# A change to a kernel

A Trainium2 kernel in raw Bass. Each change is traced through the code before it is run; then its result is given, and at the end why.

## The inputs

From the reference program:

~~~python
kernel_name = 'mk_conv_preact_d4_conv_nhwc192_9daa61'
~~~

The reference program's inputs, by name, type and shape:

~~~text
x: float32 [8, 56, 56, 192]
L0_conv_p_w: float32 [576, 192]
L0_conv_p_b: float32 [576]
L0_conv_q_w: float32 [576, 192]
L0_conv_q_b: float32 [576]
L0_conv_v_w: float32 [576, 192]
L0_conv_v_b: float32 [576]
L0_conv_o_w: float32 [192, 576]
L0_conv_o_b: float32 [192]
L0_conv_slope: float32 [1, 576]
L0_conv_t1_w0: float32 [32, 1]
L0_conv_t1_b0: float32 [32]
L0_conv_t1_ws: float32 [3, 32, 32]
L0_conv_t1_bs: float32 [3, 32]
L0_conv_t1_wo: float32 [576, 32]
L0_conv_t1_bo: float32 [576]
L0_conv_t2_w0: float32 [32, 1]
L0_conv_t2_b0: float32 [32]
L0_conv_t2_ws: float32 [3, 32, 32]
L0_conv_t2_bs: float32 [3, 32]
L0_conv_t2_wo: float32 [576, 32]
L0_conv_t2_bo: float32 [576]
L1_conv_p_w: float32 [576, 192]
L1_conv_p_b: float32 [576]
L1_conv_q_w: float32 [576, 192]
L1_conv_q_b: float32 [576]
L1_conv_v_w: float32 [576, 192]
L1_conv_v_b: float32 [576]
L1_conv_o_w: float32 [192, 576]
L1_conv_o_b: float32 [192]
L1_conv_slope: float32 [1, 576]
L1_conv_t1_w0: float32 [32, 1]
L1_conv_t1_b0: float32 [32]
L1_conv_t1_ws: float32 [3, 32, 32]
L1_conv_t1_bs: float32 [3, 32]
L1_conv_t1_wo: float32 [576, 32]
L1_conv_t1_bo: float32 [576]
L1_conv_t2_w0: float32 [32, 1]
L1_conv_t2_b0: float32 [32]
L1_conv_t2_ws: float32 [3, 32, 32]
L1_conv_t2_bs: float32 [3, 32]
L1_conv_t2_wo: float32 [576, 32]
L1_conv_t2_bo: float32 [576]
L2_conv_in_proj_w: float32 [192, 384]
L2_conv_conv_w: float32 [192, 1, 3, 3]
L2_conv_conv_b: float32 [192]
L2_conv_x_proj_w: float32 [4, 192, 44]
L2_conv_dt_w: float32 [4, 12, 192]
L2_conv_dt_b: float32 [4, 192]
L2_conv_A_logs: float32 [4, 192, 16]
L2_conv_Ds: float32 [4, 192]
L2_conv_ln_g: float32 [192]
L2_conv_ln_b: float32 [192]
L2_conv_out_w: float32 [192, 192]
L3_conv_kernel: float32 [7, 12, 16, 16]
~~~

## The kernel

This version passes the check below. Parts that the changes do not touch are left out, as marked.

~~~python
from contextlib import ExitStack
import concourse.bass as bass
from concourse import mybir
F32 = mybir.dt.float32
F32R = mybir.dt.float32r
BF16 = mybir.dt.bfloat16
ALU = mybir.AluOpType
ACT = mybir.ActivationFunctionType
BATCH, SIDE, CH = 8, 56, 192
TOK = SIDE * SIDE
HALF = CH // 2
D1 = 3 * CH
GROUPS = D1 // HALF
CHUNK = 8 * SIDE
NCHUNK = TOK // CHUNK
LAGS = 2 * SIDE
GN_EPS = 1e-5
BANK = 512
REST = 128 - HALF
# ... lines 20 to 22 left out
class Pool:
# ... lines 24 to 27 left out
    def ps(self, name, shape, dt=F32):
        return self.ctx.enter_context(self.nc.psum_tensor(f"{self.tag}.{name}", shape, dt))
    def sem(self, name):
        return self.sems.enter_context(self.nc.semaphore(f"{self.tag}.{name}"))
# ... lines 32 to 36 left out
def toeplitz_taps(nc, sems, tag, mlp, slope, rpe, consts, taps_dram):
    m = Pool(nc, sems, tag)
    with m.ctx:
# ... lines 40 to 46 left out
        decay = m.sb("decay", [HALF, GROUPS, LAGS])
# ... lines 48 to 119 left out
def tno_layer(nc, sems, tag, x_in, x_out, weights, out_w, out_b, tables, consts, taps=None, later=None):
    m = Pool(nc, sems, tag)
    with m.ctx:
# ... lines 123 to 140 left out
        ident = m.sb("ident", [HALF, HALF])
# ... lines 142 to 199 left out
        def steady(eng):
            eng.sem_inc(passed, 1)
# ... lines 202 to 262 left out
        def _(pe):
# ... lines 264 to 267 left out
            with pe.Fori(0, BATCH) as b:
# ... lines 269 to 272 left out
                with pe.Fori(0, GROUPS) as g:
# ... lines 274 to 280 left out
                    def project(kind, t, s, before):
# ... lines 282 to 284 left out
                        for q, (w, k, j) in enumerate(passes):
                            mm = pe.matmul(p_proj[0:HALF, s, 0:CHUNK],
# ... lines 287 to 298 left out
                    rows = qv[:].rearrange("p (h w) -> p h w", w=SIDE)
                    cols = qv[:].rearrange("p (h w) -> p w h", w=SIDE)
                    for n in range(TURNS):
# ... lines 302 to 309 left out
                        for e in range(4):
                            mm = pe.transpose(p_turn[0:SIDE, n % 4, e * HALF:(e + 1) * HALF],
# ... lines 312 to 318 left out
                    for n in range(TOES):
# ... lines 320 to 323 left out
                        for e in range(8):
                            c = 8 * n + e
                            mm = pe.matmul(p_toe[0:SIDE, s, e * SIDE:(e + 1) * SIDE], left[0:64 + SIDE, c, :],
# ... lines 327 to 333 left out
                    def turn_back(t):
# ... lines 335 to 337 left out
                        for e in range(8):
                            mm = pe.transpose(p_back[0:HALF, t % 2, e * SIDE:(e + 1) * SIDE],
                                              xw[:, :, 8 * t + e], ident[0:SIDE, 0:SIDE])
                        mm.then_inc(turn_ready, 1)
                    def share(t):
                        pe.wait_ge(po_done, po0 + (t + 1))
                        for j in range(2):
                            pe.wait_ge(added, added0 + (2 * t + j - 1 if t else 0))
                            pe.matmul(p_out[0:HALF, j, 0:CHUNK], wo[:, j * HALF:(j + 1) * HALF], po[:, t % 2, :],
                                      start=True, stop=True).then_inc(out_ready, 1)
# ... lines 348 to 398 left out
        def _(dve):
# ... lines 400 to 415 left out
            with dve.Fori(0, BATCH) as b:
# ... lines 417 to 446 left out
                for q, (lo, hi) in enumerate(PIECES):
# ... lines 448 to 454 left out
                    for i in range(XTILES):
                        rows = slice(REST * i, REST * (i + 1))
# ... lines 457 to 460 left out
                with dve.Fori(0, GROUPS) as g:
# ... lines 462 to 476 left out
                    def times_p(t):
# ... lines 478 to 480 left out
                        dve.tensor_tensor(po[:, t % 2, :], p_back[0:HALF, t % 2, 0:CHUNK],
                                          p_all[:, t * CHUNK:(t + 1) * CHUNK], ALU.mult).then_inc(po_done, 1)
                    def add_share(t):
                        for j in range(2):
                            dve.wait_ge(out_ready, out0 + (2 * t + j + 1))
                            place = image(j, t * CHUNK, CHUNK)
                            dve.tensor_tensor(place, place, p_out[0:HALF, j, 0:CHUNK], ALU.add).then_inc(added, 1)
# ... lines 488 to 496 left out
def conv_layer(nc, sems, tag, x_in, x_out, taps_w, consts):
    m = Pool(nc, sems, tag)
    PADDED = SIDE + 2
    with m.ctx:
# ... lines 501 to 533 left out
        def steady(eng):
            eng.sem_inc(passed, 1)
# ... lines 536 to 539 left out
        def _(sp):
            sp.sem_inc(x_stored, 16)
# ... lines 542 to 552 left out
        def _(pool):
            def load(b):
                pool.dma_start(slot(x_res, b).rearrange("p a j n -> p (a j) n"),
                               x_in[bass.ds(b, 1)].rearrange("a (j p) n -> p (a j) n", p=HALF)).then_inc(x_loaded, 16)
# ... lines 557 to 563 left out
        def _(pe):
            pe.wait_ge(const_in, 16)
            pe.sem_inc(conv_ready, 1)
# ... lines 567 to 570 left out
            def conv(b, ahead):
                added0 = pe.snap(b * OUTS)
                pe.wait_ge(normed, b * NORMS + NORMS)
                for t in range(NCHUNK):
                    if t == 3 and ahead:
                        stats(b + 1)
                    for j in range(2):
# ... lines 578 to 580 left out
                        for i, (dy, dx) in enumerate(TAPS):
                            for w, rows, q in ([(w_hi, 128, q) for q in range(XTILES)]
                                               + [(w_lo, HALF, q) for q in range(2)]):
                                mm = pe.matmul(p_conv[0:HALF, n % 4, 0:CHUNK],
# ... lines 585 to 589 left out
                        mm.then_inc(conv_ready, 1)
# ... lines 591 to 611 left out
        def _(dve):
            dve.sem_inc(added, 1)
            def stats(b):
# ... lines 615 to 639 left out
                dve.scalar_tensor_tensor(out=shift[:], in0=gs[:, 0:4:2], scalar=-1.0, in1=rstd[:],
                                         op0=ALU.mult, op1=ALU.mult).then_inc(step, 1)
                assert done[0] + 1 == STEPS
            def add(b, ns):
                out0 = dve.snap(b * OUTS + 1) if not isinstance(b, int) else b * OUTS + 1
                dve.wait_ge(normed, b * NORMS + NORMS)
                for n in ns:
# ... lines 647 to 649 left out
                    dve.tensor_tensor(place, place, p_conv[0:HALF, n % 4, 0:CHUNK], ALU.add).then_inc(added, 1)
            def split(b, j):
# ... lines 652 to 660 left out
                if j == 0:
                    for i in range(XTILES):
                        rows = slice(REST * i, REST * (i + 1))
# ... lines 664 to 668 left out
            for j in range(XTILES):
                dve.wait_ge(w_in, 16 * (j + 1))
                hi = w_hi[:, j].rearrange("p i c -> p (i c)")
                dve.tensor_copy(hi, whole[:, 0:W_SIZE]).then_inc(w_split, 1)
                if j < 2:
                    dve.wait_ge(w_split, 2 * j + 1)
                    dve.tensor_tensor(w_lo[:, j].rearrange("p i c -> p (i c)"), whole[0:HALF, 0:W_SIZE],
                                      hi[0:HALF].bitcast(F32), ALU.subtract).then_inc(w_split, 1)
# ... lines 677 to 680 left out
            with dve.Fori(0, BATCH - 1) as b:
                add(b, range(2))
                stats(b + 1)
                add(b, range(2, 5))
                split(b + 1, 0)
                add(b, range(5, 8))
                split(b + 1, 1)
                add(b, range(8, OUTS))
            add(BATCH - 1, range(OUTS))
PAIRS = 4
STATES, DIRS, RANK = 16, 4, 12
LN_EPS = 1e-5
SPAN = 784
# ... lines 694 to 699 stand in the diff
def scan_layer(nc, sems, tag, x_in, x_out, ap, z_dram, consts):
    m = Pool(nc, sems, tag)
    with m.ctx:
        U_SIZE = 16128
        u = m.sb("u", [128, U_SIZE])
        def view(at, *shape, dt=F32):
            n = 1
            for s in shape:
                n *= s
            words = n if dt is F32 else n // 2
            assert at + words <= U_SIZE
            v = u[:, at:at + words]
            if dt is not F32:
                v = v.bitcast(dt)
            if len(shape) == 2:
                return v.rearrange("p (a b) -> p a b", a=shape[0])
            if len(shape) == 3:
                return v.rearrange("p (a b c) -> p a b c", a=shape[0], b=shape[1])
            return v
        xn = view(0, 3, TOK)
        pad = view(3 * TOK, PADDED, PADDED)
        sel_f = u[0:96, 0:3 * STATES * 128].rearrange("p (a b c) -> p a b c", a=3, b=STATES)
        zs = view(U_SIZE - 2 * CHUNK, 2, CHUNK)
        f = view(0, TOK)
        rest = view(TOK, TOK)
# ... lines 725 to 734 stand in the diff
        zc, xr, oc = (view((15 + 6 * i) * CHUNK, 6, CHUNK) for i in range(3))
        xc = m.sb("xc", [128, 3, TOK])
        y = m.sb("y", [128, 3, TOK])
        d = m.sb("d", [128, TOK])
        du = m.sb("du", [128, TOK])
        bs = m.sb("bs", [96, TOK], BF16)
        cs = m.sb("cs", [96, TOK], BF16)
        sel = m.sb("sel", [96, 3, STATES, 128], BF16)
        ln1 = m.sb("ln1", [128, 1])
        state = m.sb("state", [128, STATES])
# ... lines 745 to 747 left out
        nega = m.sb("nega", [128, 3 * DIRS * STATES])
        ident = m.sb("ident", [128, 128])
# ... lines 750 to 754 left out
        mv = m.sb("mv", [128, 3, 2])
        m2 = m.sb("m2", [128, 3])
        gs = m.sb("gs", [128, 6])
        gv = m.sb("gv", [128, 3])
# ... lines 759 to 765 stand in the diff
        made2 = m.sem("made2")
        made = m.sem("made")
        x_loaded = m.sem("x_loaded")
        step = m.sem("step")
# ... lines 770 to 786 left out
        sp_done = m.sem("sp_done")
        d_step = m.sem("d_step")
        b_ready = m.sem("b_ready")
        c_ready = m.sem("c_ready")
# ... lines 791 to 796 stand in the diff
        hc_done = m.sem("hc_done")
        y_ready = m.sem("y_ready")
        y_added = m.sem("y_added")
        fin_in = m.sem("fin_in")
# ... lines 801 to 816 left out
        TILE_N = NSPAN * STATES
        CONSTS = 9
        DPIECES = [(lo, min(lo + 2, NCHUNK)) for lo in range(0, NCHUNK, 2)]
        ND = len(DPIECES)
        assert SPAN <= 2 * CHUNK
        def steady(eng):
            eng.sem_inc(passed, 1)
# ... lines 824 to 830 left out
        def image_parts(dram, pr, place, lo=0, n=TOK):
# ... lines 832 to 837 left out
        def _(sp):
# ... lines 839 to 843 left out
            with sp.Fori(0, PAIRS) as pr:
# ... lines 845 to 854 left out
                for k in range(DIRS):
# ... lines 856 to 864 left out
                    sp.wait_ge(y_ready, it * (3 * TILE_N) + RING)
                    for dst, row in ((bs, 32), (cs, 48)):
                        for e in range(2):
                            for i in range(3):
                                at = 48 * e + 16 * i
                                sp.dma_start(dst[at:at + 16, :],
                                             part[i][64 * e + row:64 * e + row + 16, :]).then_inc(gathered, 16)
                    with sp.Fori(1, 3) as i:
                        load_dt(i)
                sp.wait_ge(y_added, pr * (DIRS * 3 * NSPAN) + DIRS * 3 * NSPAN + 1)
                for s in range(2):
                    sp.wait_ge(z_stored[s], pr * (16 * ZUSES[s]) + 16 * ZUSES[s])
                def load(t):
                    s = t % 2
                    sp.dma_start(zc[:, 3 * s:3 * s + 3, :],
                                 z_dram[bass.ds(pr, 1), :, :, t * CHUNK:(t + 1) * CHUNK]
# ... lines 881 to 891 left out
                    sp.wait_ge(out_done, pr * NCHUNK + t + 2)
                    for place, dst in image_parts(x_out, pr, lambda i: oc[:, 3 * s + i, :], t * CHUNK, CHUNK):
                        sp.dma_start(dst, place).then_inc(x_stored[s], 16)
            for s in range(2):
# ... lines 896 to 902 stand in the diff
                pool.wait_ge(out_done, pr * NCHUNK + 1)
                for s in range(2):
                    pool.wait_ge(x_stored[s], pr * (64 * OUSES[s]) + 64)
                steady(pool)
                pool.memset(pad[:], 0.0).then_inc(bordered, 1)
                with pool.Fori(0, DIRS) as k:
                    it = pool.snap(pr * DIRS + k)
                    split0 = pool.snap(it * SPLITS)
                    for q, (lo, hi) in enumerate(((0, 3), (3, NCHUNK))):
                        span = slice(lo * CHUNK, hi * CHUNK)
                        pool.wait_ge(f_out, it * NCHUNK + hi)
                        steady(pool)
                        pool.tensor_copy(part[0][:, span], f[:, span]).then_inc(split, 1)
                        pool.wait_ge(split, split0 + (4 * q + 1))
                        pool.tensor_tensor(rest[:, span], f[:, span], part[0][:, span], ALU.subtract).then_inc(split, 1)
                        pool.wait_ge(split, split0 + (4 * q + 2))
                        steady(pool)
                        pool.tensor_copy(part[1][:, span], rest[:, span]).then_inc(split, 1)
# ... lines 921 to 937 stand in the diff
            pe.sem_inc(y_ready, RING)
            pe.wait_ge(const_in, 16 * CONSTS)
            pe.wait_ge(made, 1)
            def mix(w, src, out_of, i):
                for q, (w_i, s_i) in enumerate(MIX[i]):
                    mm = pe.matmul(out_of, w[:, w_i, :], src(s_i), start=(q == 0), stop=(q == len(MIX[i]) - 1))
                return mm
            with pe.Fori(0, PAIRS) as pr:
                pe.wait_ge(out_done, pr * NCHUNK + 1)
                pe.wait_ge(step, pr * STEPS + 4)
                for i in range(3):
                    mm = mix(w_gn, lambda s: mv[:, s, :], ps[:, 7, 2 * i:2 * i + 2], i)
                mm.then_inc(gn_ready, 1)
                pe.wait_ge(normed, pr * 3 + 3)
                out0 = pe.snap(pr * MIXES)
                for n in range(MIXES):
# ... lines 954 to 957 left out
                    mix(w_ssm if q < NCHUNK else w_z, lambda s: xn[:, s, t * CHUNK:(t + 1) * CHUNK],
                        ps[:, n % 4, 0:CHUNK], i).then_inc(mix_ready, 1)
                for k in range(DIRS):
# ... lines 961 to 963 left out
                    for t in range(NCHUNK):
                        if t >= 2:
                            pe.wait_ge(f_out, it * NCHUNK + (t - 1))
                        for i in range(3):
                            mm = pe.matmul(ps[:, t % 2, 0:CHUNK], w_x[:, i, :],
                                           scan_view(xc[:, i, :], k)[:, 8 * t:8 * t + 8, :],
                                           start=(i == 0), stop=(i == 2))
                        mm.then_inc(f_ready, 1)
                    pe.wait_ge(f_out, it * NCHUNK + NCHUNK)
                    steady(pe)
                    with pe.Fori(0, 3) as i:
                        ti = pe.snap(it * 3 + i)
                        sp0 = pe.snap(ti * (4 * ND))
                        pe.wait_ge(wdt_in, ti * 16 + 16)
                        for t in range(NCHUNK):
                            if t >= 4 and t % 2 == 0:
                                pe.wait_ge(sp_done, sp0 + (3 * (t // 2 - 2) + 2))
                            pe.matmul(ps[:, t % 4, 0:CHUNK], w_dt[:], f[:, t * CHUNK:(t + 1) * CHUNK],
                                      start=True, stop=True).then_inc(dt_ready, 1)
# ... lines 983 to 1034 stand in the diff
                    if t == 1:
                        pe.wait_ge(dev_done, c0 + 1)
                    elif t >= 2:
                        pe.wait_ge(out_done, c0 + t)
                    for i in range(3):
                        mm = mix(w_ln, lambda s: y[:, s, t * CHUNK:(t + 1) * CHUNK], ps[:, i, 0:CHUNK], i)
                    mm.then_inc(mean_ready, 1)
# ... lines 1042 to 1044 left out
                    mix(w_ln, lambda s: squ[:, s, :], ps[:, 6, 0:CHUNK], 2).then_inc(var_ready, 1)
                def spread_inv(t):
# ... lines 1047 to 1049 left out
                    for i in range(3):
                        mm = pe.matmul(ps[:, 3 + i, 0:CHUNK], w_spread[:, i, :], rs[:, t % 2, :], start=True, stop=True)
                    mm.then_inc(inv_ready, 1)
                moments(0)
                spread_inv(0)
                for t in range(NCHUNK):
# ... lines 1056 to 1059 left out
                    for i in range(3):
                        mm = mix(w_out, lambda s: dev[:, 3 * (t % 2) + s, :], ps[:, i, 0:CHUNK], i)
                    mm.then_inc(share_ready, 1)
                    if t + 1 < NCHUNK:
                        spread_inv(t + 1)
# ... lines 1065 to 1070 stand in the diff
            act.activation(ln1[:], ln1[:], ACT.Ln).then_inc(exp_made, 1)
            act.wait_ge(made, 1)
            with act.Fori(0, PAIRS) as pr:
                act.wait_ge(step, pr * STEPS + 9)
                act.activation(rstd[:], gv[:], ACT.Sqrt).then_inc(rstd_done, 1)
# ... lines 1076 to 1079 left out
                for n in range(MIXES):
                    i, q = n // (2 * NCHUNK), n % (2 * NCHUNK)
                    t = q % NCHUNK
                    if q >= NCHUNK:
# ... lines 1084 to 1087 left out
                        act.activation(zs[:, zi % 2, :], ps[:, n % 4, 0:CHUNK], ACT.Silu).then_inc(mix_out, 1)
                    else:
# ... lines 1090 to 1094 left out
                        act.copy(pad[:, 1 + 8 * t:9 + 8 * t, 1:1 + SIDE],
                                 ps[:, n % 4, 0:CHUNK].rearrange("p (h w) -> p h w", w=SIDE)).then_inc(mix_out, 1)
                silu_xc(2)
                for k in range(DIRS):
                    it = act.snap(pr * DIRS + k)
                    for t in range(NCHUNK):
                        act.wait_ge(f_ready, it * NCHUNK + (t + 1))
                        act.copy(f[:, t * CHUNK:(t + 1) * CHUNK], ps[:, t % 2, 0:CHUNK]).then_inc(f_out, 1)
                    with act.Fori(0, 3) as i:
                        ti = act.snap(it * 3 + i)
                        sp0 = act.snap(ti * (4 * ND))
                        dt0 = act.snap(ti * NCHUNK + 1)
                        d0 = act.snap(ti * (5 * ND))
                        bias = dtb[:, bass.ds(i * DIRS + k, 1)]
                        for h in range(2):
                            act.wait_ge(z_stored[h], (pr + 1) * (16 * ZUSES[h]))
                        steady(act)
                        for q, (lo, hi) in enumerate(DPIECES):
                            x = ps[:, lo % 4:lo % 4 + hi - lo, 0:CHUNK]
                            d_q, e_q = (v[:, lo * CHUNK:hi * CHUNK].rearrange("p (a n) -> p a n", a=hi - lo)
                                        for v in (d, du))
                            act.wait_ge(dt_ready, dt0 + hi)
                            steady(act)
# ... lines 1118 to 1120 left out
                            act.activation(e_q, e_q, ACT.Exp, scale=-1.0).then_inc(sp_done, 1)
                        for q, (lo, hi) in enumerate(DPIECES):
                            act.wait_ge(d_step, d0 + (3 * q + 1))
                            if q >= 2:
                                act.wait_ge(d_step, d0 + (3 * ND + max(2 * (q - 2), 1)))
# ... lines 1126 to 1149 stand in the diff
                for t in range(NCHUNK):
                    part_of = slice(3 * (t % 2), 3 * (t % 2) + 3)
                    act.wait_ge(dev_done, c0 + (t + 1))
                    if t >= 1:
# ... lines 1154 to 1158 left out
        def _(dve):
            dve.sem_inc(tap_done, 1)
            dve.sem_inc(scanned, RING)
            dve.sem_inc(y_added, 1)
            dve.sem_inc(out_done, 1)
            dve.sem_inc(x_stored[0], 64)
            dve.sem_inc(x_stored[1], 64)
            dve.wait_ge(const_in, 16 * CONSTS)
            dve.memset(ln1[:], 1.0).then_inc(made2, 1)
            dve.tensor_copy(sel[:], sel_f).then_inc(made2, 1)
            dve.tensor_tensor(dsum[:], vec[:, :, V_D], vec[:, :, V_D + 1], ALU.add).then_inc(made2, 1)
            for q in (2, 3):
                dve.wait_ge(made2, q + 1)
                dve.tensor_tensor(dsum[:], dsum[:], vec[:, :, V_D + q], ALU.add).then_inc(made2, 1)
            dve.tensor_tensor(dtb[:].rearrange("p (i k) -> p i k", i=3), vec[:, :, V_DT:V_A],
                              vec[:, :, V_DT:V_A], ALU.add).then_inc(made2, 1)
            dve.wait_ge(exp_made, 2)
            dve.tensor_scalar(nega[:].rearrange("p (i n) -> p i n", i=3), vec[:, :, V_A:V_END], -1.0, None,
                              ALU.mult).then_inc(made2, 1)
            dve.wait_ge(made2, 7)
            dve.sem_inc(made, 1)
            with dve.Fori(0, PAIRS) as pr:
# ... lines 1181 to 1207 left out
                for i in range(3):
                    dve.tensor_scalar(xn[:, i, :], xn[:, i, :], rstd[:, i:i + 1], shift[:, i:i + 1],
                                      ALU.mult, ALU.add).then_inc(normed, 1)
                tap0 = dve.snap(pr * (3 * TAPS9) + 1)
                for i in range(3):
                    dve.wait_ge(mix_out, pr * MIXES + (2 * NCHUNK * i + NCHUNK + 1))
                    acc = xc[:, i, :].rearrange("p (h w) -> p h w", w=SIDE)
                    for q in range(TAPS9):
# ... lines 1216 to 1220 left out
                        else:
                            dve.wait_ge(tap_done, tap0 + (TAPS9 * i + q))
                            dve.scalar_tensor_tensor(out=acc, in0=src, scalar=w, in1=acc, op0=ALU.mult,
                                                     op1=ALU.add).then_inc(tap_done, 1)
                for i in range(3):
                    dve.wait_ge(xc_done, pr * 3 + (i + 1))
                    dve.tensor_scalar(y[:, i, :], xc[:, i, :], dsum[:, i:i + 1], None, ALU.mult).then_inc(y_init, 1)
                for k in range(DIRS):
# ... lines 1229 to 1231 left out
                    with dve.Fori(0, 3) as i:
                        ti = dve.snap(it * 3 + i)
# ... lines 1234 to 1236 left out
                        for q, (lo, hi) in enumerate(DPIECES):
                            span = slice(lo * CHUNK, hi * CHUNK)
                            dve.wait_ge(sp_done, sp0 + (3 * q + 3))
                            dve.tensor_scalar(one_e[:, span], du[:, span], 1.0, None, ALU.add).then_inc(d_step, 1)
                            dve.wait_ge(d_step, d0 + (3 * q + 1))
                            dve.scalar_tensor_tensor(out=du[:, span], in0=one_e[:, span], scalar=-1.0,
                                                     in1=du[:, span], op0=ALU.add, op1=ALU.subtract).then_inc(d_step, 1)
                            dve.wait_ge(d_step, d0 + (3 * q + 2))
                            dve.tensor_tensor(d[:, span], d[:, span], du[:, span], ALU.subtract).then_inc(d_step, 1)
                        def times_u(q):
                            dve.wait_ge(d_step, d0 + (3 * ND + max(2 * q, 1)))
                            lo, hi = DPIECES[q]
                            span = slice(lo * CHUNK, hi * CHUNK)
                            du_q, d_q = (v[:, span].rearrange("p (a b) -> p a b", b=SIDE) for v in (du, d))
                            rows = slice(8 * lo, 8 * hi)
                            if k % 2:
                                du_q, d_q, rows = du_q[:, ::-1, ::-1], d_q[:, ::-1, ::-1], slice(SIDE - 8 * hi, SIDE - 8 * lo)
                            dve.tensor_tensor(du_q, d_q, u_k[:, rows, :], ALU.mult).then_inc(d_step, 1)
                        for q, (lo, hi) in enumerate(DPIECES):
                            span = slice(lo * CHUNK, hi * CHUNK)
                            dve.wait_ge(sp_done, sp0 + (3 * ND + q + 1))
                            if q == 0:
                                dve.wait_ge(d_step, d0 + 3 * ND)
                            dve.scalar_tensor_tensor(out=d[:, span], in0=t_ln[:, q % 2, 0:(hi - lo) * CHUNK], scalar=ln1[:],
                                                     in1=d[:, span], op0=ALU.subtract, op1=ALU.add)\
                               .then_inc(d_step, 1)
                            if q >= 1:
                                times_u(q - 1)
                        times_u(ND - 1)
                        dve.wait_ge(d_step, d0 + 5 * ND)
                        dve.wait_ge(kept, ti * TILE_N + STATES)
                        steady(dve)
# ... lines 1269 to 1277 stand in the diff
                            rows = SPAN // SIDE
                            total = ps[:, 6:8, 0:HSPAN].rearrange("p a (r w) -> p a r w", w=SIDE)
                            row = c * rows
                            if k % 2:
                                total, row = total[:, ::-1, ::-1, ::-1], c * -rows + (SIDE - rows)
# ... lines 1283 to 1302 stand in the diff
                        scan_span(NSPAN - 1, False, True)
                        add_y(NSPAN - 1)
                dve.wait_ge(y_added, (pr + 1) * (DIRS * 3 * NSPAN) + 1)
                c0 = dve.snap(pr * NCHUNK)
# ... lines 1307 to 1310 left out
                def deviate(t):
                    dve.wait_ge(mean_ready, c0 + (t + 1))
                    dve.tensor_tensor(dev[:, half(t), :], y[:, :, t * CHUNK:(t + 1) * CHUNK], ps[:, 0:3, 0:CHUNK],
                                      ALU.subtract).then_inc(dev_done, 1)
                def invert(t):
                    dve.wait_ge(var_ready, c0 + (t + 1))
                    dve.tensor_scalar(rs[:, t % 2, :], ps[:, 6, 0:CHUNK], LN_EPS, None, ALU.add)\
# ... lines 1318 to 1322 left out
                for t in range(NCHUNK):
                    dv = dev[:, half(t), :]
                    dve.wait_ge(inv_ready, c0 + (t + 1))
                    dve.tensor_tensor(dv, dv, ps[:, 3:6, 0:CHUNK], ALU.mult).then_inc(gate_step, 1)
# ... lines 1327 to 1329 left out
                    for i in range(3):
                        dve.tensor_scalar(dv[:, i, :], dv[:, i, :], vec[:, i, V_G:V_G + 1], vec[:, i, V_B:V_B + 1],
                                          ALU.mult, ALU.add).then_inc(gate_step, 1)
                    dve.wait_ge(gate_step, gate0 + (GATES * t + 4))
                    dve.wait_ge(fin_in, pr * (80 * NCHUNK) + 80 * (t + 1))
                    dve.tensor_tensor(dv, dv, zc[:, half(t), :], ALU.mult).then_inc(gate_step, 1)
# ... lines 1336 to 1339 left out
                    dve.tensor_tensor(oc[:, half(t), :], xr[:, half(t), :], ps[:, 0:3, 0:CHUNK],
                                      ALU.add).then_inc(out_done, 1)
def host_layout(arrays):
# ... lines 1343 to 1373 left out
    mult = (k[:, None] + sign[:, None] * k[None, :]) % 6 + 6 * (s[:, None] ^ s[None, :])
# ... lines 1375 to 1400 left out
    spread = np.zeros((128, 3, 128), np.float32)
# ... lines 1402 to 1417 left out
    sel = np.zeros((2, 3, STATES, 3, STATES, 128), np.float32)
# ... lines 1419 to 1442 left out
        scan_layer(nc, sems, "L2", x2, x3, ap, z, consts)
# ... lines 1444 to 1456 left out
~~~

## The check

Each version is built for the chip and then run in the instruction-level simulator with its race detector on. The run must end, and the outputs must be finite and agree with the reference within bounds. A version can fail by a data race, a semaphore race, a deadlock, NaN or inf, wrong values, a read of memory that it has not written, or a refusal by the build. The simulator fills memory that was never written with NaN and refuses most reads of bytes that still belong to an earlier tile.

## Change 1, to the kernel above

~~~diff
--- before.py
+++ after.py
@@ -694,6 +694,19 @@
 HSPAN = SPAN // 2
 RING = 4
 NSPAN = TOK // SPAN
+POOLED = (3, 7, 11, 15)
+LEAD = 4
+ITEMS = STATES + len(POOLED)
+def pooled(n):
+    return n % STATES in POOLED
+def pooled_before(n):
+    return n // STATES * len(POOLED) + sum(p < n % STATES for p in POOLED)
+def vector_before(n):
+    return n - pooled_before(n)
+def item_of_c(n):
+    return pooled_before(n + LEAD) + n
+def item_of_b(n):
+    return item_of_c(n - LEAD) + 1
 PADDED = SIDE + 2
 MIX = [[(0, 0), (1, 2)], [(0, 1), (2, 2)], [(3, 0), (4, 1), (5, 2)]]
 V_CONV, V_CB, V_G, V_B, V_D, V_DT, V_A, V_END = 0, 9, 10, 11, 12, 16, 20, 84
@@ -725,10 +738,12 @@
         part = [view(2 * TOK + i * TOK // 2, TOK, dt=BF16) for i in range(3)]
         one_e = view(7 * TOK // 2, TOK)
         t_ln = view(9 * TOK // 2, 2, 2 * CHUNK)
+        bb = view(TOK, SPAN)
+        db_pool = view(TOK + SPAN, SPAN)
         hs = view(TOK + RING * SPAN, RING, SPAN)
         hc = view(TOK + 2 * RING * SPAN, RING, SPAN)
         da = view(TOK + 3 * RING * SPAN, 2, SPAN)
-        cb = view(TOK + (3 * RING + 2) * SPAN, 2, SPAN)
+        cb = [view(TOK + at * SPAN, SPAN) for at in (2, 3, 3 * RING + 2, 3 * RING + 3)]
         dev = view(0, 6, CHUNK)
         squ = view(6 * CHUNK, 3, CHUNK)
         rs = view(9 * CHUNK, 2, CHUNK)
@@ -759,7 +774,7 @@
         rstd = m.sb("rstd", [128, 3])
         shift = m.sb("shift", [128, 3])
         ps = m.ps("ps", [128, 8, BANK])
-        db = [ps[:, 2 * r:2 * r + 2, :].rearrange("p a n -> p (a n)")[:, 0:SPAN] for r in range(2)]
+        duo = [ps[:, 2 * r:2 * r + 2, :].rearrange("p a n -> p (a n)")[:, 0:SPAN] for r in range(2)]
         passed = m.sem("passed")
         const_in = m.sem("const_in")
         exp_made = m.sem("exp_made")
@@ -791,6 +806,7 @@
         c_out = m.sem("c_out")
         a_ready = m.sem("a_ready")
         b_done = m.sem("b_done")
+        pool_b = m.sem("pool_b")
         zeroed = m.sem("zeroed")
         scanned = m.sem("scanned")
         kept = m.sem("kept")
@@ -896,7 +912,6 @@
                 sp.wait_ge(x_stored[s], 64 * OUSES[s] * PAIRS + 64)
         @block.gpsimd
         def _(pool):
-            pool.sem_inc(kept, STATES)
             pool.sem_inc(hc_done, RING)
             pool.wait_ge(made, 1)
             with pool.Fori(0, PAIRS) as pr:
@@ -921,17 +936,31 @@
                         pool.wait_ge(split, split0 + (4 * q + 3))
                         pool.tensor_tensor(part[2][:, span], rest[:, span], part[1][:, span], ALU.subtract)\
                             .then_inc(split, 1)
-                    with pool.Fori(0, 3 * NSPAN) as c:
-                        n0 = pool.snap((it * (3 * NSPAN) + c) * STATES)
-                        for n in range(STATES):
-                            r = n % RING
-                            pool.wait_ge(scanned, n0 + (n + 1 + RING))
+                    with pool.Fori(0, 3) as i:
+                        ti = pool.snap(it * 3 + i)
+                        def times_b(c, n, i0):
+                            pool.wait_ge(c_out, i0 + (item_of_b(n) + 1))
                             steady(pool)
-                            pool.tensor_copy(state[:, n:n + 1], hs[:, r, SPAN - 1:SPAN]).then_inc(kept, 1)
-                            pool.wait_ge(c_out, n0 + (n + 1))
-                            pool.wait_ge(y_ready, n0 + (n + 1))
-                            pool.tensor_tensor(hc[:, r, :], hs[:, r, :], cb[:, n % 2, :], ALU.mult)\
-                                .then_inc(hc_done, 1)
+                            pool.tensor_tensor(db_pool, bb, du[:, bass.ds((c + n // STATES) * SPAN, SPAN)], ALU.mult)\
+                                .then_inc(pool_b, 1)
+                        def times_c_span(c, last):
+                            n0 = pool.snap((ti * NSPAN + c) * STATES)
+                            i0 = pool.snap((ti * NSPAN + c) * ITEMS)
+                            for n in range(STATES):
+                                pool.wait_ge(scanned, n0 + (n + 1 + RING))
+                                pool.wait_ge(c_out, i0 + (item_of_c(n) + 1))
+                                pool.wait_ge(y_ready, n0 + (n + 1))
+                                pool.tensor_tensor(hc[:, n % RING, :], hs[:, n % RING, :], cb[n % RING], ALU.mult)\
+                                    .then_inc(hc_done, 1)
+                                if pooled(n + LEAD) and (n + LEAD < STATES or not last):
+                                    times_b(c, n + LEAD, i0)
+                        pool.wait_ge(d_step, ti * (5 * ND) + 5 * ND)
+                        for n in POOLED:
+                            if n < LEAD:
+                                times_b(0, n, pool.snap(ti * (NSPAN * ITEMS)))
+                        with pool.Fori(0, NSPAN - 1) as c:
+                            times_c_span(c, False)
+                        times_c_span(NSPAN - 1, True)
         @block.tensor
         def _(pe):
             pe.sem_inc(dt_ready, 1)
@@ -983,52 +1012,65 @@
                         pe.wait_ge(sp_done, sp0 + 3 * ND)
                         pe.wait_ge(gathered, it * GATHER + GATHER)
                         steady(pe)
+                        def spread(rows, c, n, at, lo, hi):
+                            start = (c + n // STATES) * SPAN + lo
+                            return pe.matmul(at, sel[:, bass.ds(i, 1), n % STATES, :].rearrange("p a m -> p (a m)"),
+                                             rows[:, bass.ds(start, hi - lo)], start=True, stop=True)
                         def b_row(c, n, n0):
+                            if pooled(n):
+                                return
                             if n >= 2:
                                 pe.wait_ge(scanned, n0 + (n - 1 + RING))
                                 steady(pe)
-                            at = (c + n // STATES) * SPAN
-                            for lo, hi in ((0, BANK), (BANK, SPAN)):
-                                mm = pe.matmul(db[n % 2][:, lo:hi],
-                                               sel[:, bass.ds(i, 1), n % STATES, :].rearrange("p a m -> p (a m)"),
-                                               bs[:, bass.ds(at + lo, hi - lo)], start=True, stop=True)
-                            mm.then_inc(b_ready, 1)
-                        def c_row(c, n, n0):
-                            if n >= 1:
-                                pe.wait_ge(c_out, n0 + n)
+                            spread(bs, c, n, duo[n % 2][:, 0:BANK], 0, BANK)
+                            spread(bs, c, n, duo[n % 2][:, BANK:SPAN], BANK, SPAN).then_inc(b_ready, 1)
+                        def row_item(rows, c, n, i0, item):
+                            if item:
+                                pe.wait_ge(c_out, i0 + item)
                                 steady(pe)
-                            at = (c + n // STATES) * SPAN
+                            spread(rows, c, n, ps[:, 4, 0:HSPAN], 0, HSPAN)
+                            spread(rows, c, n, ps[:, 5, 0:HSPAN], HSPAN, SPAN).then_inc(c_ready, 1)
+                        def c_row(c, n, i0, last):
+                            row_item(cs, c, n, i0, item_of_c(n))
+                            if pooled(n + LEAD) and (n + LEAD < STATES or not last):
+                                row_item(bs, c, n + LEAD, i0, item_of_b(n + LEAD))
+                        def share(n, n0, y0):
+                            pe.wait_ge(hc_done, n0 + (n + 1 + RING))
+                            if n == 0:
+                                pe.wait_ge(y_added, y0 + 1)
                             for h in range(2):
-                                mm = pe.matmul(ps[:, 4 + h, 0:HSPAN],
-                                               sel[:, bass.ds(i, 1), n % STATES, :].rearrange("p a m -> p (a m)"),
-                                               cs[:, bass.ds(at + h * HSPAN, HSPAN)], start=True, stop=True)
-                            mm.then_inc(c_ready, 1)
-                        def sum_span(c, last):
+                                mm = pe.matmul(ps[:, 6 + h, 0:HSPAN], ident[:],
+                                               hc[:, n % RING, h * HSPAN:(h + 1) * HSPAN],
+                                               start=(n % STATES == 0), stop=(n % STATES == STATES - 1))
+                            mm.then_inc(y_ready, 1)
+                        LAG = 3
+                        def sum_span(c, first, last):
                             n0 = pe.snap((ti * NSPAN + c) * STATES)
-                            def share(n):
-                                pe.wait_ge(hc_done, n0 + (n + 1 + RING))
-                                if n == 0:
-                                    pe.wait_ge(y_added, ti * NSPAN + c + 1)
-                                for h in range(2):
-                                    mm = pe.matmul(ps[:, 6 + h, 0:HSPAN], ident[:],
-                                                   hc[:, n % RING, h * HSPAN:(h + 1) * HSPAN],
-                                                   start=(n == 0), stop=(n == STATES - 1))
-                                mm.then_inc(y_ready, 1)
+                            i0 = pe.snap((ti * NSPAN + c) * ITEMS)
+                            y0 = pe.snap(ti * NSPAN + c)
                             for n in range(STATES):
+                                if n + 2 < STATES or not last:
+                                    b_row(c, n + 2, n0)
+                                if n >= LAG or not first:
+                                    share(n - LAG, n0, y0)
                                 if n + 3 < STATES or not last:
-                                    b_row(c, n + 3, n0)
-                                if n + 2 < STATES or not last:
-                                    c_row(c, n + 2, n0)
-                                share(n)
+                                    c_row(c, n + 3, i0, last)
+                            if last:
+                                for n in range(STATES - LAG, STATES):
+                                    share(n, n0, y0)
                         first = pe.snap(ti * TILE_N)
+                        i0 = pe.snap(ti * (NSPAN * ITEMS))
                         b_row(0, 0, first)
-                        c_row(0, 0, first)
                         b_row(0, 1, first)
-                        b_row(0, 2, first)
-                        c_row(0, 1, first)
-                        with pe.Fori(0, NSPAN - 1) as c:
-                            sum_span(c, False)
-                        sum_span(NSPAN - 1, True)
+                        for n in POOLED:
+                            if n < LEAD:
+                                row_item(bs, 0, n, i0, item_of_b(n))
+                        for n in range(3):
+                            c_row(0, n, i0, False)
+                        sum_span(0, True, False)
+                        with pe.Fori(1, NSPAN - 1) as c:
+                            sum_span(c, False, False)
+                        sum_span(NSPAN - 1, False, True)
                 pe.wait_ge(y_added, (pr + 1) * (DIRS * 3 * NSPAN) + 1)
                 c0 = pe.snap(pr * NCHUNK)
                 def moments(t):
@@ -1065,6 +1107,7 @@
         @block.scalar
         def _(act):
             act.sem_inc(mix_out, 1)
+            act.sem_inc(kept, STATES)
             act.wait_ge(const_in, 16 * CONSTS)
             act.activation(vec[:, :, V_A:V_END], vec[:, :, V_A:V_END], ACT.Exp).then_inc(exp_made, 1)
             act.wait_ge(made2, 1)
@@ -1126,24 +1169,52 @@
                             act.activation(t_ln[:, q % 2, 0:(hi - lo) * CHUNK], one_e[:, lo * CHUNK:hi * CHUNK], ACT.Ln)\
                                .then_inc(sp_done, 1)
                         def decay(c, n, n0):
-                            act.wait_ge(scanned, n0 + (n + 3))
-                            steady(act)
-                            act.activation(da[:, n % 2, :], d[:, bass.ds((c + n // STATES) * SPAN, SPAN)], ACT.Exp,
+                            if n >= 2:
+                                act.wait_ge(scanned, n0 + (n - 1 + RING))
+                                steady(act)
+                            act.activation(duo[n % 2] if pooled(n) else da[:, n % 2, :],
+                                           d[:, bass.ds((c + n // STATES) * SPAN, SPAN)], ACT.Exp,
                                            scale=nega[:, bass.ds(i * (DIRS * STATES) + (k * STATES + n % STATES), 1)])\
                                .then_inc(a_ready, 1)
+                        def copy_row(out):
+                            act.copy(out.rearrange("p (a n) -> p a n", a=2), ps[:, 4:6, 0:HSPAN]).then_inc(c_out, 1)
+                        def copy_b(n, i0, q0):
+                            act.wait_ge(c_ready, i0 + (item_of_b(n) + 1))
+                            if pooled_before(n):
+                                act.wait_ge(pool_b, q0 + pooled_before(n))
+                            copy_row(bb)
+                        def copy_c(n, n0, i0, q0, last):
+                            act.wait_ge(c_ready, i0 + (item_of_c(n) + 1))
+                            act.wait_ge(hc_done, n0 + (n + 1))
+                            copy_row(cb[n % RING])
+                            if pooled(n + LEAD) and (n + LEAD < STATES or not last):
+                                copy_b(n + LEAD, i0, q0)
                         def decay_span(c, last):
                             n0 = act.snap((ti * NSPAN + c) * STATES)
+                            i0 = act.snap((ti * NSPAN + c) * ITEMS)
+                            q0 = act.snap((ti * NSPAN + c) * len(POOLED))
                             for n in range(STATES):
-                                if n + 1 < STATES or not last:
-                                    decay(c, n + 1, n0)
-                                act.wait_ge(c_ready, n0 + (n + 1))
-                                act.wait_ge(hc_done, n0 + (n + 3))
-                                act.copy(cb[:, n % 2, :].rearrange("p (a n) -> p a n", a=2),
-                                         ps[:, 4:6, 0:HSPAN]).then_inc(c_out, 1)
+                                if n + 2 < STATES or not last:
+                                    decay(c, n + 2, n0)
+                                else:
+                                    act.wait_ge(scanned, n0 + (n + 1 + RING))
+                                    steady(act)
+                                act.copy(state[:, n:n + 1], hs[:, n % RING, SPAN - 1:SPAN]).then_inc(kept, 1)
+                                if n + 2 < STATES or not last:
+                                    copy_c(n + 2, n0, i0, q0, last)
                         act.wait_ge(d_step, d0 + (3 * ND + 1))
                         act.wait_ge(sp_done, sp0 + 4 * ND)
-                        decay(0, 0, act.snap(ti * (NSPAN * STATES)))
+                        first = act.snap(ti * (NSPAN * STATES))
+                        i0 = act.snap(ti * (NSPAN * ITEMS))
+                        q0 = act.snap(ti * (NSPAN * len(POOLED)))
+                        decay(0, 0, first)
                         act.wait_ge(d_step, d0 + 5 * ND)
+                        decay(0, 1, first)
+                        for n in POOLED:
+                            if n < LEAD:
+                                copy_b(n, i0, q0)
+                        for n in range(2):
+                            copy_c(n, first, i0, q0, False)
                         for c in range(NSPAN):
                             decay_span(c, c == NSPAN - 1)
                 c0 = act.snap(pr * NCHUNK)
@@ -1269,9 +1340,11 @@
                         dve.memset(state[:], 0.0).then_inc(zeroed, 1)
                         dve.wait_ge(zeroed, ti + 1)
                         steady(dve)
-                        def times_b(c, n, n0):
-                            dve.wait_ge(b_ready, n0 + (n + 1))
-                            dve.tensor_tensor(db[n % 2], db[n % 2],
+                        def times_b(c, n, v0):
+                            if pooled(n):
+                                return
+                            dve.wait_ge(b_ready, v0 + (vector_before(n) + 1))
+                            dve.tensor_tensor(duo[n % 2], duo[n % 2],
                                               du[:, bass.ds((c + n // STATES) * SPAN, SPAN)], ALU.mult).then_inc(b_done, 1)
                         def add_y(c):
                             dve.wait_ge(y_ready, ti * TILE_N + (c * STATES + (STATES + RING)))
@@ -1283,20 +1356,32 @@
                             place = image_view(tile(y, i), k)[:, bass.ds(row, rows), :]\
                                 .rearrange("p (a r) w -> p a r w", a=2)
                             dve.tensor_tensor(place, place, total, ALU.add).then_inc(y_added, 1)
+                        def scan(n, n0, v0, q0):
+                            dve.wait_ge(a_ready, n0 + (n + 1))
+                            if pooled(n):
+                                dve.wait_ge(pool_b, q0 + (pooled_before(n) + 1))
+                            else:
+                                dve.wait_ge(b_done, v0 + (vector_before(n) + 1))
+                            dve.wait_ge(kept, n0 + (n + 1 + STATES - RING))
+                            dve.wait_ge(hc_done, n0 + (n + 1))
+                            a, b = (duo[n % 2], db_pool) if pooled(n) else (da[:, n % 2, :], duo[n % 2])
+                            dve.tensor_tensor_scan(hs[:, n % RING, :], a, b, state[:, n:n + 1],
+                                                   ALU.mult, ALU.add).then_inc(scanned, 1)
                         def scan_span(c, first, last):
                             n0 = dve.snap((ti * NSPAN + c) * STATES)
-                            for n in range(STATES):
-                                if n + 1 < STATES or not last:
-                                    times_b(c, n + 1, n0)
-                                dve.wait_ge(a_ready, n0 + (n + 1))
-                                dve.wait_ge(b_done, n0 + (n + 1))
-                                dve.wait_ge(kept, n0 + (n + 1))
-                                dve.wait_ge(hc_done, n0 + (n + 1))
-                                dve.tensor_tensor_scan(hs[:, n % RING, :], da[:, n % 2, :], db[n % 2],
-                                                       state[:, n:n + 1], ALU.mult, ALU.add).then_inc(scanned, 1)
-                                if n == 1 and not first:
+                            v0 = dve.snap((ti * NSPAN + c) * vector_before(STATES))
+                            q0 = dve.snap((ti * NSPAN + c) * pooled_before(STATES))
+                            for n in range(0, STATES, 2):
+                                scan(n, n0, v0, q0)
+                                scan(n + 1, n0, v0, q0)
+                                if n == 2 and not first:
                                     add_y(c - 1)
-                        times_b(0, 0, dve.snap(ti * TILE_N))
+                                if n + 2 < STATES or not last:
+                                    times_b(c, n + 2, v0)
+                                    times_b(c, n + 3, v0)
+                        v0 = dve.snap(ti * (NSPAN * vector_before(STATES)))
+                        times_b(0, 0, v0)
+                        times_b(0, 1, v0)
                         scan_span(0, True, False)
                         with dve.Fori(1, NSPAN - 1) as c:
                             scan_span(c, False, False)
~~~

### Trace

1. Hunks in order.
- Constants: POOLED = (3,7,11,15), LEAD 4, ITEMS 20 and the counting helpers.
- Views of u: new bb and db_pool, and cb becomes four slots.
- `db` becomes `duo` (PSUM banks 0-1 and 2-3).
- New semaphore pool_b.
- GpSimd loses the state copy and the initial `kept` increment. It gains `times_b` for pooled n.
- TensorE: pooled B rows go through banks 4 and 5 as items, and shares lag by 3.
- ScalarE: gains the initial `kept`, the state copy, bb copies, and decay into duo for pooled n.
- VectorE: scans in pairs, with new wait counts and add_y after scan 3.

2. Do the item numbers agree? item_of_b(3) = pooled_before(3)-1+1 = 0. C rows 0, 1, 2 are items 1, 2, 3; c3 = 1+3 = 4; b7 = 5; c4 = 2+4 = 6; c15 = 4+15 = 19; b19 = 20, which is item 0 of the next span. c16 = 5+16 = 21. In the last span b19 is skipped by `n + LEAD < STATES or not last` on TensorE, ScalarE and GpSimd alike. The total is 1+20+20+20+19 = 80 = 4*20 per ti, so the next i0 holds.

3. Addresses in u, in words (TOK 3136, SPAN 784): bb 3136-3920, db_pool 3920-4704, cb[0] and cb[1] 4704-6272, hs 6272-9408, hc 9408-12544, da 12544-14112, cb[2] and cb[3] 14112-15680. The end is below 16128. bb, db_pool, cb[0] and cb[1] lie on `rest`. At the start of a k, can ScalarE write bb while GpSimd still reads rest? TensorE's item 0 follows `pe.wait_ge(gathered, ...)`, and the gather reads part[2], the last split's output; its own wait on split stands in left-out lines. At the next k, GpSimd waits f_out. ScalarE gives that only after waiting for every scan, so db_pool is free.

4. Are the slots guarded? Scan n waits hc_done n0+n+1. With 4 initial increments this means product n-4 is done. It waits kept n0+n+13; with 16 initial increments, copies through n-4 are done. Both readers of hs[n%4] are therefore covered. cb[n%4] is rewritten after hc_done n0+n+1, which is product n-4. bb for n=7 waits pool_b q0+1, which is product 3. db_pool for 7 is written after GpSimd's own product hc(3), which waited scan 3. state[n] in the next span needs a copy made 16 places back, well inside n-4.

5. PSUM. decay(3) writes duo[1] (banks 2 and 3) after scanned n0+2+4, so scan 1 is finished. TensorE skips b_row(3), and b_row(5) waits n0+4+4, which is scan 3. For pooled n the scan takes a from PSUM and b from SBUF; otherwise it is the reverse. That is one PSUM tensor input either way, as the Trainium skill's PSUM page requires. GpSimd's operands bb, du and db_pool are all SBUF. ScalarE's duo output is fp32. Banks 4 and 5 are refilled only after c_out reaches the item, and 6 and 7 restart after y_added.

6. Does the order deadlock? TensorE trip 0: b_row(2) needs scan 0, c3 needs c2 copied in ScalarE trip 0, and b7 needs c3 copied in ScalarE trip 1, after scan 1. Scan 1 uses b_row(1), issued in the prologue. Trip 2 issues b_row(4) after scan 2, then share(-1), then c5 after c4 is copied, which needs hc(0). VectorE does scans 2 and 3, then add_y(c-1) needs share(-1), already issued by TensorE trip 2. Trip 3: b_row(5) after scan 3, then share(0) after add_y. Middle trip 8: b_row(10) needs scan 8; share(5); c11 needs c10; b15 needs c11 copied after scan 9, and scan 9 uses b_row(9) from trip 7. Last span: shares 10, 11, 12 in trips 13-15, then 13, 14, 15; over the whole tile y_ready gains 64. No cycle appears.

7. The state copy moved engines. What did its old place order? Before, GpSimd copied state[n] ahead of the product hc(n). Hence hc_done, then y_ready, then y_added also covered that hs read. Now ScalarE reads hs by `act.copy(state[:, n:n + 1], hs[:, n % RING, SPAN - 1:SPAN])`, signalled only on `kept`. Inside a tile the scan's kept wait covers it, and VectorE's memset waits `kept, ti * TILE_N + STATES`.

8. What about the end of a pair? SyncE waits `y_added, pr * (DIRS * 3 * NSPAN) + DIRS * 3 * NSPAN + 1`, then z_stored, which concerns the earlier z stores. It then loads zc. zc starts at 15*448 = 6720 and ends at 9408, on top of hs. The last elements of hs slots 0 to 3 are words 7055, 7839, 8623 and 9407, all within zc. load(0) writes 6720-8064 and load(1) writes 8064-9408.

9. Is ScalarE's read ordered before these loads through another semaphore? In the last span, trip 13 does the state copy of 13 and then copy_c(15). Product 15 waits that c_out, and the Trainium skill's PSUM page calls ScalarE's queue strict FIFO. Copies 12 and 13 are therefore covered, which clears load(0). Trips 14 and 15 have `n + 2 < STATES or not last` false: they wait for the scan, copy state and increment kept. Nobody downstream of y_added waits on kept for these two; scan 15 asks only for copies through 11. The final chain is scan 15, hc(15), share(15), add_y(3), y_added, SyncE. ScalarE's copies of 14 (word 8623) and 15 (word 9407) are outside it.

10. Does anything else hold load(1) back? It is the first use of that zc half in the pair, so buffer reuse needs no wait. The issuing lines are left out and could contain one. The printed waits of SyncE name only y_added, z_stored and out_done. If load(1) is prefetched, its DMA write races the ScalarE reads. In time the DMA would usually come later, so values would likely survive, but nothing orders the pair.

11. Other pair-end overlaps: squ and rs lie on bb, db_pool and cb[0], whose last reads precede scanned or hc_done and so y_added. xr lies on hc, read by the shares before y_ready. At the next tile one_e and t_ln do not touch hs. At the next k, part overlaps hs, but f_out comes from ScalarE after its state copies.

12. Weighing: counts, slots and banks hold, and no cycle or wrong value is found. The forecast is a data race at the first pair's end: SyncE's load into zc's second half against ScalarE's state copies of n = 14 and 15 from hs. The remaining doubt is a wait in the left-out lines before load(1).

Verdict before the run: it fails with a data race (chance of passing: 22 in 100).

### Result

The version failed with a data race.

~~~text
RaceCondition: Single-core race (core 0)
WRITE(L2.u) without proper synchronization with prior op READ(L2.u) which is Activation instruction #6841, but this WRITE is only synchronized with Activation instructions through #6840. The current op is SDMA packets on HWDGE queue of SP (qSPDynamicHW) engines 0,1,2,3,4,5,6,7,8,9,10,11,12,13,14,15 (#533 on engine 0).
Prior Instruction I-13866 : ACT TensorCopy out=[dt.float32@L2.state_set+14:[[16, 128], [1, 1]]] in=[dt.float32@L2.u_set+8623:[[16128, 128], [1, 1]]]  update:S[L2.kept]++1
Current Instruction I-4030 :  SP DMACopy wait:S[L2.fin_in]>=R[SP_tmp_4027] out=[dt.float32@L2.u_set+8064:[[16128, 128], [448, 3], [1, 448]], R64[SP_bcreg0_lo:SP_bcreg0_hi]] in=[dt.float32@z_set:R[SP_tmp_3640][[3136, 384], [1, 1], [1, 448]], R64[SP_bcreg0_lo:SP_bcreg0_hi]] queue=qSPDynamicHW mode=Copy oob_is_err=True cce_op=AluOpType.bypass single_packet=False ant_dge_precooked=False  update:S[L2.fin_in]+=16
~~~

## Trying a fix

Steps 9 and 10 found this fault: the read at `u+8623` into `state+14` is ScalarE's copy 14, instruction #6841; the load written at `u+8064` is SyncE's second `zc` half, ordered only through #6840. SyncE must wait for the pair's `kept` total.

~~~diff
--- before.py
+++ after.py
@@ -889,4 +889,5 @@
                         load_dt(i)
                 sp.wait_ge(y_added, pr * (DIRS * 3 * NSPAN) + DIRS * 3 * NSPAN + 1)
+                sp.wait_ge(kept, pr * (DIRS * 3 * TILE_N) + DIRS * 3 * TILE_N + STATES)
                 for s in range(2):
                     sp.wait_ge(z_stored[s], pr * (16 * ZUSES[s]) + 16 * ZUSES[s])
~~~

Each pair adds 12 * 64 = 768 to `kept` above the initial 16, so the wait asks 784, 1552, 2320 and 3088 and covers copies 14 and 15. ScalarE reaches these copies without SyncE's help, and later increments follow the counted ones on ScalarE. No space is added. The remaining risk is a later fault, in the gated tail or the next pair, that this race hid. Chance of passing: 88 in 100.

The patched version passed the check.

The run confirms that the added wait closes the race, and it reports no second one; the patched version was not run on a chip. It cures the fault and keeps the whole change, but load(0), already covered, now waits for copies 14 and 15 too. "ScalarE reaches these copies without SyncE's help" is too wide: `pe.wait_ge(gathered, it * GATHER + GATHER)` needs SyncE's earlier loads, though nothing after the wait.

## Why change 1 failed

The rule comes from the message: a write must be ordered after every earlier read of its bytes, even one whose result is dead. Before the change, the copy's place ahead of the `hc` product gave that order through `hc_done`. The state that the last span's copies leave is dead: before the next tile's scans `dve.memset(state[:], 0.0)` overwrites it after a `kept` wait, and after the last tile no scan reads it. A late read on a chip would put an unused value in `state`, while `zc` receives its data intact.

The trace in hindsight. Steps 7 to 9 decided it: the moved copy, the overlap and the chain that stops after trip 13. Copy 15 at word 9407 had the same gap; no run names it, and the wait in the patched version orders it too.

Step 10 is false in "The printed waits of SyncE name only y_added, z_stored and out_done": `y_ready` and `x_stored` are printed too, though neither covers the copies. Its doubt about a left-out wait is settled: the load waits on `fin_in`, which did not order it. Step 9 is too wide in "Nobody downstream of y_added waits on kept for these two": VectorE's wait before the next tile's memset does, as step 7 says, but at a pair's end that wait comes in the next pair, too late to hold back this load. The remark in step 10 that values would likely survive rested on a timing guess; the code gives a firmer reason, the dead state.

To carry over. When a side read such as a state copy moves to another engine, check that whatever later reuses the buffer is ordered after that engine's last trips, not only after the main result chain. A read whose result is discarded still needs that order or removal.
